# A change to a kernel

A Trainium2 kernel in Tile for eight cores. Each change is traced through the code before it is run; then its result is given, and at the end why.

## The inputs

From the reference program:

~~~python
kernel_name = 'mk_vit_tower_d1_tok_img512_r4_7d5888'
~~~

The reference program's inputs, by name, type and shape, before any split over the cores:

~~~text
x: bfloat16 [64, 3, 64, 64]
L0_tok_W: bfloat16 [128, 768]
L0_tok_b: bfloat16 [128]
L0_attn_Wq: bfloat16 [128, 128]
L0_attn_bq: bfloat16 [128]
L0_attn_Wk: bfloat16 [128, 128]
L0_attn_bk: bfloat16 [128]
L0_attn_Wv: bfloat16 [128, 128]
L0_attn_bv: bfloat16 [128]
L0_attn_Wo: bfloat16 [128, 128]
L0_attn_bo: bfloat16 [128]
L0_ffn_ln_g: bfloat16 [128]
L0_ffn_ln_b: bfloat16 [128]
L0_ffn_w_r: bfloat16 [8, 128]
L0_ffn_b_r: bfloat16 [8]
L0_ffn_W1: bfloat16 [8, 128, 512]
L0_ffn_b1: bfloat16 [8, 512]
L0_ffn_W2: bfloat16 [8, 512, 128]
L0_ffn_b2: bfloat16 [8, 128]
~~~

## The kernel

This version passes the check below.

~~~python
from contextlib import ExitStack
import math
from concourse import mybir
from concourse.libnrt import (
    PhysicalAddress,
    get_dma_mask_from_physical,
    logical_to_physical_core_id,
)
F32 = mybir.dt.float32
BF = mybir.dt.bfloat16
ACT = mybir.ActivationFunctionType
OP = mybir.AluOpType
AX = mybir.AxisListType
SCALE = 1.0 / 128.0**0.5
EPS = 1e-5
WARM = (4, 4, 4, 4, 4)
def _terms(v):
    out = []
    for _ in range(3):
        m, e = math.frexp(v)
        out.append(math.ldexp(int(m * 256), e - 8))
        v -= out[-1]
    return out
def input_shard_spec():
    return {"x": (("core_a", "core_b", "hbm"), None, None, None)}
def kernel(tc, ins, outs):
    nc = tc.nc
    with (
        tc.sbuf_pool(name="sb", bufs=1) as sb,
        tc.psum_pool(name="ps", bufs=1) as ps,
        tc.manual_schedule(),
    ):
        _body(nc, tc, sb, ps, ins, outs[0])
def _body(nc, tc, sb, ps, ins, out):
    def t(shape, name, dt=BF, **kw):
        return sb.tile(shape, dt, name=name, **kw)
    def mm(o, lhsT, rhs, start=False, stop=False):
        nc.tensor.matmul(o, lhsT, rhs, start=start, stop=stop, skip_group_check=True)
    def psum(name, tag, cols=128, dt=F32):
        return ps.tile([128, cols], dt, name=name, offset=2048 * tag)
    xa = t([96, 2, 512], "xa")
    W = [t([128, 384], f"tokW{g}") for g in range(2)]
    qkvo = t([128, 4, 128], "qkvo")
    W1 = t([128, 8, 512], "W1")
    W2 = t([128, 8, 4, 128], "W2")
    pad = t([128, 648], "pad")
    pad2 = t([128, 640], "pad2")
    ident = t([128, 128], "ident")
    cfill = t([128, 128], "cfill")
    cen = t([128, 128], "cen")
    cols = t([128, 2], "cols")
    nc.gpsimd.dma_start(out=W[1][:], in_=ins["L0_tok_W"][:, 384:768])
    xv = ins["x"][:, :, :, :].flatten().rearrange("(j p f) -> p j f", j=2, p=96)
    for j in range(2):
        nc.sync.dma_start(out=xa[:, j, :], in_=xv[:, j, :])
    nc.sync.dma_start(out=W[0][:], in_=ins["L0_tok_W"][:, 0:384])
    nc.scalar.preload_act_table_set("natural_log_exp_and_others")
    ones = t([128, 128], "ones")
    nc.vector.memset(ones[:], 1.0)
    nc.vector.memset(cfill[:], 1.0 - 1.0 / 128)
    nc.vector.memset(pad[:].bitcast(F32), 0.0)
    navg = t([128, 1], "navg")
    nc.vector.memset(navg[:], -1.0 / 128)
    avg = t([128, 128], "avg")
    nc.vector.memset(avg[:], 1.0 / 128)
    for i, n in ((1, "Wk"), (0, "Wq"), (2, "Wv"), (3, "Wo")):
        nc.sync.dma_start(out=qkvo[:, i, :], in_=ins["L0_attn_" + n][:, :])
    nc.gpsimd.affine_select(
        out=ident[:], in_=ones[:], pattern=[[-1, 128]], base=0, channel_multiplier=1,
        compare_op=OP.is_equal, fill=0.0,
    )
    nc.gpsimd.affine_select(
        out=cen[:], in_=cfill[:], pattern=[[-1, 128]], base=0, channel_multiplier=1,
        compare_op=OP.is_equal, fill=-1.0 / 128,
    )
    nc.gpsimd.dma_start(out=cols[:, 0:1], in_=ins["L0_tok_b"][:, None])
    mhalf = t([128, 1], "mhalf", F32)
    nc.gpsimd.memset(mhalf[:], -0.5)
    nc.gpsimd.dma_start(out=pad[0:1, 128:256], in_=ins["L0_attn_bq"][None, :])
    nc.gpsimd.memset(pad2[:].bitcast(F32), 0.0)
    nc.gpsimd.dma_start(out=pad[0:1, 256:384], in_=ins["L0_attn_bv"][None, :])
    nc.gpsimd.dma_start(out=pad2[0:8, 0:512], in_=ins["L0_ffn_b1"][:, :])
    def in_terms(name, v):
        m = t([128, 128], name)
        nc.gpsimd.memset(m[:].bitcast(F32), 0.0)
        for i, x in enumerate(_terms(v)):
            nc.gpsimd.memset(m[32 * i : 32 * i + 1, :], x)
        return m
    eps1 = in_terms("eps1", EPS)
    wkm = t([128, 9, 128], "wkm")
    nc.vector.memset(wkm[:].rearrange("p h d -> p (h d)").bitcast(F32), 0.0)
    perm = t([96, 3, 2, 4, 4], "perm")
    idv = ident[0:96, 0:96].rearrange("p (b c h f) -> p f c b h", b=4, c=3, h=4, f=2)
    for hf in range(2):
        nc.vector.tensor_copy(out=perm[:, :, hf], in_=idv[:, hf])
    permf = perm[:].rearrange("p c f b h -> p (c f b h)")
    Sel = t([128, 8, 8, 16], "Sel")
    nc.vector.tensor_copy(
        out=Sel[:], in_=ident[:].rearrange("p (b j) -> p b j", b=8)[:, :, None, :].broadcast_to([128, 8, 8, 16])
    )
    R = t([128, 8, 128], "R")
    nc.scalar.copy(out=R[:], in_=ident[:, 0:8, None].broadcast_to([128, 8, 128]))
    wkd = wkm[:].rearrange("p h d -> p (h d)").rearrange("p (h d) -> p h d", d=144)[:, :, 0:16]
    nc.gpsimd.tensor_copy(out=wkd, in_=qkvo[:, 1, :].rearrange("p (h d) -> p h d", h=8))
    Zq = t([128, 1152], "Zq")
    nc.gpsimd.memset(Zq[:].bitcast(F32), 0.0)
    blocks = t([128, 8, 16], "blocks")
    nc.gpsimd.affine_select(
        out=blocks[:], in_=ones[:].rearrange("p (h j) -> p h j", h=8), pattern=[[-16, 8], [0, 16]],
        base=0, channel_multiplier=1, compare_op=OP.is_ge, fill=0.0,
    )
    nc.gpsimd.affine_select(
        out=blocks[:], in_=blocks[:], pattern=[[16, 8], [0, 16]],
        base=15, channel_multiplier=-1, compare_op=OP.is_ge, fill=0.0,
    )
    blk = blocks[:].rearrange("p h j -> p (h j)")
    def load_W1(k):
        nc.sync.dma_start(
            out=W1[:, 4 * k : 4 * k + 4, :], in_=ins["L0_ffn_W1"][4 * k : 4 * k + 4].rearrange("e d f -> d e f")
        )
    def load_W2(k):
        nc.sync.dma_start(
            out=W2[:, 4 * k : 4 * k + 4, :, :],
            in_=ins["L0_ffn_W2"][4 * k : 4 * k + 4].rearrange("e (p c) d -> p e c d", c=4),
        )
    nc.sync.dma_start(out=pad[0:8, 512:640], in_=ins["L0_ffn_w_r"][:, :])
    nc.sync.dma_start(out=pad[8:9, 512:640], in_=ins["L0_ffn_ln_g"][None, :])
    nc.sync.dma_start(out=pad[9:10, 512:640], in_=ins["L0_ffn_ln_b"][None, :])
    load_W1(0)
    nc.sync.dma_start(out=pad[0:1, 640:648], in_=ins["L0_ffn_b_r"][None, :])
    nc.sync.dma_start(out=cols[:, 1:2], in_=ins["L0_attn_bo"][:, None])
    nc.sync.dma_start(out=pad[0:1, 0:128], in_=ins["L0_tok_b"][None, :])
    nc.sync.dma_start(out=pad[1:2, 0:128], in_=ins["L0_attn_bo"][None, :])
    load_W2(0)
    nc.sync.dma_start(out=pad2[0:8, 512:640], in_=ins["L0_ffn_b2"][:, :])
    b17 = t([128, 4], "b17")
    nc.sync.dma_start(out=b17[:], in_=ins["L0_ffn_b1"][7].rearrange("(p c) -> p c", c=4))
    load_W1(1)
    load_W2(1)
    eps2 = in_terms("eps2", EPS * EPS / (1.0 + EPS))
    with ExitStack() as stack:
        xap = t([96, 2, 4, 8, 16], "xap")
        xt = t([128, 6, 2, 2, 16, 2], "xt")
        Wc = t([128, 6, 128], "Wc")
        xT = [(psum("xT0", 1, 384), 0), (psum("xT1a", 2, 192), 0), (psum("xT1b", 0, 192), 2)]
        Wch = [W[k // 3][:, 128 * (k % 3) : 128 * (k % 3) + 128] for k in range(6)]
        KW = tuple((k, k + 1, tag) for k, tag in enumerate((3, 7, 4, 5, 1, 2)))
        Wcp = [psum(f"Wcp{g}", tag, 128 * (b - a)) for g, (a, b, tag) in enumerate(KW)]
        def xevac(j, par, eng):
            src, o = xT[j] if j == 0 else xT[1 + par]
            o = 192 * par if j == 0 else 0
            eng(
                out=xt[:, :, par, j].rearrange("p k t w -> p w k t"),
                in_=src[:, o : o + 192].rearrange("p (w k t) -> p w k t", w=2, k=6),
            )
        warm = psum("warm", 6, 512)
        for n in WARM:
            mm(warm[:, 0 : 128 * n], ones[:], ones[:, None, :].broadcast_to([128, n, 128]), start=True, stop=True)
        for j in range(2):
            pieces = (slice(0, 4),) if j == 0 else (slice(0, 4, 2), slice(1, 4, 2))
            for w in pieces:
                nc.vector.tensor_copy(
                    out=xap[:, j, w], in_=xa[:, j, :].rearrange("p (r w k) -> p w r k", r=8, w=4)[:, w]
                )
            for s in range(4):
                wp = 2 * (s % 2) + s // 2
                dst, o = (xT[0][0], 96 * s) if j == 0 else (xT[1 + s // 2][0], 96 * (s % 2))
                mm(dst[:, o : o + 96], xap[:, j, wp].rearrange("p r k -> p (r k)"), permf, start=(o == 0), stop=True)
        for g, (a, b, tag) in enumerate(KW):
            for k in range(a, b):
                mm(Wcp[g][:, 128 * (k - a) : 128 * (k - a) + 128], Wch[k], cen[:], start=(k == a), stop=True)
        def wevac(g, eng):
            a, b, _ = KW[g]
            eng(out=Wc[:, a:b, :].rearrange("p k d -> p (k d)"), in_=Wcp[g][:])
        xevac(0, 0, nc.scalar.copy)
        xevac(0, 1, nc.scalar.copy)
        xevac(1, 0, nc.vector.tensor_copy)
        xevac(1, 1, nc.scalar.copy)
        for k in range(6):
            wevac(k, nc.scalar.copy if k % 2 else nc.vector.tensor_copy)
        hcT = psum("hcT", 6)
        mm(hcT[:], cen[:], cols[:, 0:1].broadcast_to([128, 128]), start=True)
        xnat = [xt[:, k].rearrange("p r j t w -> p (j t w) r") for k in range(6)]
        xpos = [xt[:, k].rearrange("p r j t w -> p (r j t w)") for k in range(6)]
        for k in range(6):
            mm(hcT[:], Wc[:, k, :], xnat[k], stop=(k == 5))
        WTp = psum("WTp", 3, 768, BF)
        rs = t([128, 1], "rs", F32)
        nc.vector.tensor_reduce(out=rs[:], in_=qkvo[:, 3, :], axis=AX.X, op=OP.add)
        def halves(name, *tags):
            return [psum(f"{name}{i}", tag, 64) for i, tag in enumerate(tags)]
        def pair(name, dt=BF):
            return [t([128, 64], f"{name}{i}", dt) for i in range(2)]
        sq = pair("sq_")
        for i in range(2):
            nc.scalar.activation(out=sq[i][:], in_=hcT[:, 64 * i : 64 * i + 64], func=ACT.Square)
        KT = ((0, 48), (48, 80), (80, 128))
        kp = [psum("kp0", 1, 384), None, psum("kp2", 0, 384)]
        wb = psum("wb", 2, 6)
        for k in range(6):
            mm(wb[:, k : k + 1], Wch[k], navg[:], start=(k == 0), stop=True)
        def wtrans(ks):
            for k in ks:
                nc.tensor.transpose(WTp[:, 128 * k : 128 * k + 128], Wch[k], ident[:])
        wtrans(range(4))
        var = halves("var", 7, 4)
        for i in range(2):
            mm(var[i][:], eps1[:], ones[:, 0:64], start=True)
        for i in range(2):
            mm(var[i][:], avg[:], sq[i][:], stop=True)
        wtrans(range(4, 6))
        hcs = t([128, 128], "hcs")
        nc.vector.tensor_copy(out=hcs[:], in_=hcT[:])
        def heads(g, src):
            a, b = KT[g]
            n = b - a
            for h in range(8):
                mm(kp[g][:, n * h : n * h + n], wkm[:, h, :], src[:, a:b], start=(h == 0), stop=True)
        qp = psum("qp", 5)
        mm(qp[:], pad[:, 128:256], ones[:], start=True)
        heads(0, hcs)
        heads(2, hcs)
        wbs = t([128, 6], "wbs")
        nc.vector.tensor_copy(out=wbs[:], in_=wb[:])
        ms = t([128, 1], "ms", F32)
        nc.vector.tensor_scalar(out=ms[:], in0=rs[:], scalar1=-1.0 / 128, scalar2=None, op0=OP.mult)
        rb = pair("rb", F32)
        for i in range(2):
            nc.scalar.activation(out=var[i][:], in_=var[i][:], func=ACT.Ln)
        for i in range(2):
            nc.scalar.activation(out=rb[i][:], in_=var[i][:], func=ACT.Exp, scale=-0.5)
        Wt = t([128, 6, 128], "Wt")
        nc.scalar.copy(out=Wt[:].rearrange("p k d -> p (k d)"), in_=WTp[:])
        hnT = t([128, 128], "hnT")
        for i in range(2):
            o = 64 * i
            nc.vector.tensor_tensor(out=hnT[:, o : o + 64], in0=hcT[:, o : o + 64], in1=rb[i][:], op=OP.mult)
        kp[1] = psum("kp1", 2, 256)
        vt = psum("vt", 4)
        zeroed = psum("zeroed", 7, 512)
        mm(zeroed[:], Zq[:, 16:144], R[:, 0:4].rearrange("p e t -> p (e t)"), start=True)
        mm(vt[:], ones[:], pad[:, 256:384], start=True)
        mm(qp[:], qkvo[:, 0, :], hnT[:], stop=True)
        heads(1, hnT)
        mm(vt[:], hnT[:], qkvo[:, 2, :], stop=True)
        gbp = psum("gbp", 5, 128, BF)
        zqv = Zq[:].rearrange("p (b t) -> p b t", t=144)[:, :, 0:16]
        nc.scalar.copy(out=zqv, in_=qp[:].rearrange("p (b t) -> p b t", b=8))
        hps = {}
        O = {}
        TAG = (1, 6, 4, 5, 2, 3, 0, 7)
        def bias1(e, cs=range(4), less=0):
            if e in (2, 4) and e not in hps:
                pair = psum(f"hp{e}", TAG[e], 1024)
                hps[e, e + 1] = pair
                hps[e], hps[e + 1] = pair[:, 0:512], pair[:, 512:1024]
            elif e not in hps:
                hps[e] = psum(f"hp{e}", TAG[e], 512)
            for c in cs:
                n = 128 - less if c == 3 else 128
                mm(hps[e][:, 128 * c : 128 * c + n], pad2[:, c:512:4], R[:, e, 0:n], start=(c == 0))
        bias1(0, (0, 1))
        nc.tensor.transpose(gbp[:], pad[:, 512:640], ident[:])
        Kg = [t([128, (b - a) // 16, 8, 16], f"K{g}") for g, (a, b) in enumerate(KT)]
        vs = t([128, 128], "vs")
        def kviews(g):
            return (
                Kg[g][:].rearrange("p b h j -> p h b j"),
                kp[g][:].rearrange("p (h b j) -> p h b j", h=8, j=16),
            )
        for g in (0, 2):
            a, b = KT[g]
            o, i = kviews(g)
            r = rb[a // 64][:, a % 64 : a % 64 + b - a].rearrange("p (b j) -> p b j", j=16)[:, None].broadcast_to([128, 8, (b - a) // 16, 16])
            nc.vector.tensor_tensor(out=o, in0=i, in1=r, op=OP.mult)
        o, i = kviews(1)
        nc.scalar.copy(out=o, in_=i)
        nc.scalar.copy(out=vs[:], in_=vt[:])
        wbB = t([128, 6, 128], "wbB")
        nc.gpsimd.tensor_copy(out=wbB[:], in_=wbs[:, :, None].broadcast_to([128, 6, 128]))
        WoC = t([128, 128], "WoC")
        nc.gpsimd.tensor_scalar(out=WoC[:], in0=qkvo[:, 3, :], scalar1=ms[:], scalar2=None, op0=OP.add)
        gbt = t([128, 10], "gbt", F32)
        nc.scalar.copy(out=gbt[:], in_=gbp[:, 0:10])
        gw = t([128, 8], "gw")
        nc.gpsimd.tensor_copy(out=gw[:], in_=gbt[:, 0:8])
        every = t([128, 4, 256], "every")
        nc.gpsimd.memset(every[:].rearrange("p r d -> p (r d)").bitcast(F32), 0.0)
        cc = stack.enter_context(
            tc.collective(replica_groups=[list(range(8))], shared_outs=[every[:]], sems=1)
        )
        Kb = [
            Kg[g][:, b].rearrange("p h j -> p (h j)") for g, (lo, hi) in enumerate(KT) for b in range((hi - lo) // 16)
        ]
        VT = ((3, 5), (5, 8), (0, 3))
        vp = [psum("vp0", 2, 256), psum("vp1", 3, 384), psum("vp2", 4, 384)]
        Vg = [t([128, hi - lo, 128], f"V{g}") for g, (lo, hi) in enumerate(VT)]
        Vb = {lo + b: Vg[g][:, b, :] for g, (lo, hi) in enumerate(VT) for b in range(hi - lo)}
        def vrep(g):
            lo, hi = VT[g]
            for b in range(lo, hi):
                mm(
                    vp[g][:, (b - lo) * 128 : (b - lo) * 128 + 128], Sel[:, b].rearrange("p h j -> p (h j)"), vs[:],
                    start=(b == lo), stop=True,
                )
        def vmask(g, src):
            n = VT[g][1] - VT[g][0]
            nc.vector.tensor_tensor(
                out=Vg[g][:], in0=src.rearrange("p (b d) -> p b d", b=n),
                in1=blk[:, None, :].broadcast_to([128, n, 128]), op=OP.mult,
            )
        sC = psum("sC", 6)
        def scores(bs):
            for b in bs:
                mm(sC[:], Zq[:, 128 * b : 128 * b + 128], Kb[b], start=(b == 0), stop=(b == 7))
        scores((0, 1, 2))
        scores((3, 4))
        scores((5, 6, 7))
        sT = [zeroed[:, 0:64], psum("sT1", 5, 64)]
        for g in range(3):
            vrep(g)
        for b in range(8):
            o = 16 * (b % 4)
            mm(sT[b // 4][:, o : o + 16], Kb[b], Zq[:, 144 * b : 144 * b + 16], start=(b == 4))
        Vr = [t([128, 256], "Vr0"), t([128, 384], "Vr1")]
        for g in range(2):
            nc.scalar.copy(out=Vr[g][:], in_=vp[g][:])
        nm = t([128, 8], "nm")
        nc.vector.tensor_reduce(
            out=nm[:], in_=sC[:].rearrange("p (h j) -> p h j", h=8), axis=AX.X, op=OP.max, negate=True
        )
        nmb = t([128, 8, 16], "nmb")
        nc.vector.tensor_copy(out=nmb[:], in_=nm[:, :, None].broadcast_to([128, 8, 16]))
        vmask(2, vp[2][:])
        vmask(0, Vr[0][:])
        vmask(1, Vr[1][:])
        bias1(0, (2, 3))
        for i in range(2):
            mm(sT[i][:], nmb[:].rearrange("p h j -> p (h j)"), ident[:, 64 * i : 64 * i + 64], stop=True)
        P = pair("P")
        for i in range(2):
            nc.scalar.activation(out=P[i][:], in_=sT[i][:], func=ACT.Exp, scale=SCALE)
        x1 = psum("x1", 0)
        mm(x1[:], ones[:], pad[:, 0:128], start=True)
        for k in range(3):
            mm(x1[:], xpos[k], Wt[:, k, :])
        hT2 = halves("hT2_", 2, 3)
        for c in range(2):
            for i in range(2):
                mm(hT2[i][:], cen[:], cols[:, c : c + 1].broadcast_to([128, 64]), start=(c == 0))
        def embed(w, ks):
            for k in ks:
                for i in range(2):
                    mm(hT2[i][:], w[:, k, :], xnat[k][:, 32 * i : 32 * i + 32])
        den = [psum("den0", 6, 64), zeroed[:, 64:128]]
        at = halves("at", 5, 4)
        def denom(i):
            mm(den[i][:], blk, P[i][:], start=(i == 0), stop=True)
        def attend(i):
            for b in range(4 * i, 4 * i + 4):
                o = 16 * (b % 4)
                mm(at[i][:, o : o + 16], Vb[b], P[i][:, o : o + 16], start=(o == 0), stop=(o == 48))
        embed(Wt, range(1))
        denom(0)
        embed(Wt, range(1, 2))
        denom(1)
        attend(0)
        embed(Wt, range(2, 6))
        attend(1)
        embed(wbB, range(6))
        var2 = [psum("var2_0", 6, 64), zeroed[:, 128:192]]
        rd = pair("rd", F32)
        for i in range(2):
            nc.scalar.activation(out=den[i][:], in_=den[i][:], func=ACT.Ln)
        for i in range(2):
            nc.scalar.activation(out=rd[i][:], in_=den[i][:], func=ACT.Exp, scale=-1.0)
        for i in range(2):
            mm(var2[i][:], eps2[:], ones[:, 0:64], start=(i == 0))
        A = pair("A")
        Ap = t([128, 2, 64], "Ap")
        for i in range(2):
            nc.vector.tensor_tensor(out=A[i][:], in0=at[i][:], in1=rd[i][:], op=OP.mult)
            nc.scalar.copy(
                out=Ap[:, :, 32 * i : 32 * i + 32], in_=A[i][:].rearrange("p (m r) -> p r m", r=2)
            )
        mm(hT2[0][:], WoC[:], A[0][:], stop=True)
        mm(x1[:], xpos[3], Wt[:, 3, :])
        mm(hT2[1][:], WoC[:], A[1][:], stop=True)
        for k in range(4, 6):
            mm(x1[:], xpos[k], Wt[:, k, :])
        io = t([128, 8], "io", F32)
        nc.gpsimd.iota(io[:], pattern=[[1, 8]], base=0, channel_multiplier=0, allow_small_or_imprecise_dtypes=True)
        sq2 = pair("sq2_")
        hg = t([128, 128], "hg", F32)
        for i in range(2):
            nc.scalar.activation(out=sq2[i][:], in_=hT2[i][:], func=ACT.Square)
        for i in range(2):
            nc.vector.tensor_scalar(
                out=hg[:, 64 * i : 64 * i + 64], in0=hT2[i][:], scalar1=gbt[:, 8:9], scalar2=None, op0=OP.mult
            )
        bias1(2, (0, 1))
        mm(x1[:], Ap[:].rearrange("p r m -> p (r m)"), qkvo[:, 3, :], stop=True)
        mm(var2[0][:], avg[:], sq2[0][:], stop=True)
        bias1(2, (2,))
        mm(var2[1][:], avg[:], sq2[1][:], stop=True)
        bias1(2, (3,))
        bias1(3)
        bias1(4)
        rb2 = t([128, 128], "rb2", F32)
        for i in range(2):
            nc.scalar.activation(out=var2[i][:], in_=var2[i][:], func=ACT.Ln, scale=1.0 + EPS)
        for i in range(2):
            nc.scalar.activation(out=rb2[:, 64 * i : 64 * i + 64], in_=var2[i][:], func=ACT.Exp, scale=-0.5)
        nc.scalar.preload_act_table_set("gelu_and_others")
        bias1(1)
        bias1(6, less=8)
        bias1(5, (0, 1, 2))
        st = t([128, 6], "st", F32)
        mv = t([128, 2], "mv", F32)
        nc.vector.bn_stats(out=st[:], in_=x1[:])
        x1s = t([128, 128], "x1s", F32)
        nc.vector.tensor_copy(out=x1s[:], in_=x1[:])
        va = t([128, 1], "va", F32)
        ry = t([128, 1], "ry", F32)
        z = t([128, 128], "z", F32)
        gbf = t([128, 128], "gbf")
        nc.gpsimd.memset(gbf[:], 0.0)
        nc.vector.tensor_tensor(
            out=z[:].rearrange("p (r m) -> p m r", r=2), in0=hg[:].rearrange("p (m r) -> p m r", r=2),
            in1=rb2[:].rearrange("p (m r) -> p m r", r=2), op=OP.mult,
        )
        nc.vector.bn_aggr(out=mv[:], in_=st[:])
        h2 = t([128, 128], "h2")
        nc.vector.tensor_scalar(out=h2[:], in0=z[:], scalar1=gbt[:, 9:10], scalar2=None, op0=OP.add)
        nc.vector.tensor_scalar(out=va[:], in0=mv[:, 1:2], scalar1=EPS, scalar2=None, op0=OP.add)
        nc.gpsimd.tensor_tensor(out=ry[:], in0=va[:], in1=mhalf[:], op=OP.pow)
        ry1 = t([128, 1], "ry1", F32)
        mr = t([128, 1], "mr", F32)
        nc.gpsimd.tensor_scalar(out=ry1[:], in0=ry[:], scalar1=1.0, scalar2=None, op0=OP.add)
        nc.gpsimd.tensor_tensor(out=mr[:], in0=ry[:], in1=mv[:, 0:1], op=OP.mult)
        acc = t([128, 9, 128], "acc", F32)
        res = t([128, 128], "res", F32)
        nc.gpsimd.tensor_scalar(
            out=res[:], in0=x1s[:], scalar1=ry1[:], scalar2=mr[:], op0=OP.mult, op1=OP.subtract
        )
        h2l = t([128, 128], "h2l")
        nc.vector.scalar_tensor_tensor(
            out=h2l[:], in0=z[:], scalar=gbt[:, 9:10], in1=h2[:], op0=OP.add, op1=OP.subtract
        )
        hps[7] = zeroed
        nc.vector.tensor_copy(
            out=hps[7][:].rearrange("p (c t) -> p c t", c=4), in_=b17[:, :, None].broadcast_to([128, 4, 128])
        )
        lg = hps[6][:, 504:512]
        mm(lg, ones[:], pad[:, 640:648])
        hids = {}
        def up(e):
            for c in range(4):
                mm(hps[e][:, 128 * c : 128 * c + 128], W1[:, e, c::4], h2[:], stop=True)
        def gelu(es, parts):
            src = hps[es]
            es = es if isinstance(es, tuple) else (es,)
            cs = []
            c0 = 0
            for n in parts:
                h = t([128, n, 128], f"hid{es[0]}_{c0}")
                cs += [h[:, c, :] for c in range(n)]
                nc.scalar.activation(
                    out=h[:].rearrange("p c t -> p (c t)"), in_=src[:, 128 * c0 : 128 * (c0 + n)], func=ACT.Gelu
                )
                c0 += n
            for i, e in enumerate(es):
                hids[e] = cs[4 * i : 4 * i + 4]
        up(0)
        bias1(5, (3,))
        gelu(0, (4,))
        up(1)
        mm(lg, h2[:], gw[:])
        mm(lg, h2l[:], gw[:], stop=True)
        gelu(1, (4,))
        top = t([128, 8], "top", F32)
        nc.vector.max(out=top[:], in_=lg)
        hs = t([128, 1], "hs", F32)
        nc.vector.tensor_tensor(out=hs[:], in0=top[:, 0:1], in1=top[:, 1:2], op=OP.add)
        idx = t([128, 8], "idx", mybir.dt.uint32)
        nc.vector.max_index(out=idx[:], in_max=top[:], in_values=lg)
        nc.vector.scalar_tensor_tensor(
            out=lg, in0=hs[:].broadcast_to([128, 8]), scalar=-0.5, in1=lg, op0=OP.mult, op1=OP.add
        )
        th = t([128, 8], "th", F32)
        up(2)
        up(3)
        nc.scalar.activation(out=th[:], in_=lg, func=ACT.Tanh)
        gelu((2, 3), (8,))
        gt = t([128, 2, 8], "gt", F32)
        nc.vector.tensor_tensor(
            out=gt[:], in0=io[:, None, :].broadcast_to([128, 2, 8]), in1=idx[:, 0:2, None].broadcast_to([128, 2, 8]),
            op=OP.is_equal,
        )
        sel = t([128, 8], "sel", F32)
        nc.vector.tensor_tensor(out=sel[:], in0=gt[:, 0, :], in1=gt[:, 1, :], op=OP.add)
        nc.vector.tensor_copy(out=lg, in_=hps[6][:, 496:504])
        selh = t([128, 8], "selh", F32)
        nc.vector.tensor_scalar(out=selh[:], in0=sel[:], scalar1=0.5, scalar2=None, op0=OP.mult)
        gate = t([128, 8], "gate", F32)
        nc.vector.scalar_tensor_tensor(out=gate[:], in0=th[:], scalar=1.0, in1=selh[:], op0=OP.add, op1=OP.mult)
        nc.gpsimd.tensor_copy(out=gbf[:, 0:8], in_=gate[:])
        osb = t([128, 128], "osb")
        def down(e):
            O[e] = psum(f"o{e}", (1, 6, 5, 1, 6, 2, 3, 5)[e])
            for c in range(4):
                mm(O[e][:], hids[e][c], W2[:, e, c, :], start=(c == 0), stop=(c == 3))
        def gated(e, out, in1):
            nc.vector.scalar_tensor_tensor(
                out=out, in0=O[e][:], scalar=gate[:, e : e + 1], in1=in1, op0=OP.mult, op1=OP.add
            )
        down(0)
        up(4)
        up(5)
        gelu((4, 5), (8,))
        gated(0, acc[:, 0, :], res[:])
        down(1)
        nc.vector.tensor_scalar(out=acc[:, 1, :], in0=O[1][:], scalar1=gate[:, 1:2], scalar2=None, op0=OP.mult)
        up(6)
        gelu(6, (4,))
        gTp = psum("gTp", 4, 128, BF)
        nc.tensor.transpose(gTp[:], gbf[:], ident[:])
        gT = t([128, 128], "gT")
        nc.vector.tensor_copy(out=gT[:], in_=gTp[:])
        down(2)
        gated(2, acc[:, 2, :], acc[:, 0, :])
        down(3)
        gated(3, acc[:, 3, :], acc[:, 1, :])
        up(7)
        gelu(7, (3, 1))
        b2p = psum("b2p", 4)
        mm(b2p[:], gT[:], pad2[:, 512:640], start=True, stop=True)
        nc.vector.tensor_tensor(out=acc[:, 8, :], in0=b2p[:], in1=acc[:, 2, :], op=OP.add)
        down(4)
        gated(4, acc[:, 4, :], acc[:, 3, :])
        down(5)
        gated(5, acc[:, 5, :], acc[:, 8, :])
        down(6)
        ends = t([128, 2, 128], "ends")
        gated(6, ends[:, 0, :], acc[:, 4, :])
        down(7)
        gated(7, ends[:, 1, :], acc[:, 5, :])
        nc.vector.tensor_tensor(out=osb[:], in0=ends[:, 0, :], in1=ends[:, 1, :], op=OP.add)
        for arm in tc.SwitchCoreId([mybir.EngineType.Pool], n=128):
            rank = arm.logical % 8
            phys = [
                logical_to_physical_core_id(arm.logical - rank + r, arm.node_id_4, trn_type="TRN2") for r in range(8)
            ]
            assert phys[rank] == arm.pa.phys
            pa = PhysicalAddress.from_phys(phys[0], node_id=arm.node_id_4)
            mask = get_dma_mask_from_physical(phys[rank], phys[0])
            p0 = 64 * (rank % 2)
            for k in range(2):
                cc.remote_dma(
                    every[p0 : p0 + 64, rank // 2, 128 * k : 128 * k + 128], osb[64 * k : 64 * k + 64, :],
                    remote_sem=cc.sems[0], pid=pa.pnc, routing_id=pa.rid, dma_engine_mask=mask,
                )
            if rank == 0:
                total = sum(2 * bin(get_dma_mask_from_physical(p, phys[0])).count("1") for p in phys)
                cc.wait_inc(cc.sems[0], total, acquire=[every[:]])
    ov = out.rearrange("b n d -> (b n d)").rearrange("(r p f) -> p r f", p=128, f=256)
    nc.sync.dma_start(out=ov, in_=every[:])
~~~

## The check

Each version is built for the chip and then run in the instruction-level simulator with its race detector on. The run must end, and the outputs must be finite and agree with the reference within bounds. A version can fail by a data race, a semaphore race, a deadlock, NaN or inf, wrong values, a read of memory that it has not written, or a refusal by the build. The simulator fills memory that was never written with NaN and refuses most reads of bytes that still belong to an earlier tile. Tile gives a tile its slot at its first write; tiles of one tag take their slots in the order in which the code first writes them, while other ready work may be reordered; a deadlock over slots is found when the kernel is built.

## Change 1, to the kernel above

~~~diff
--- before.py
+++ after.py
@@ -391,12 +391,12 @@
         io = t([128, 8], "io", F32)
         nc.gpsimd.iota(io[:], pattern=[[1, 8]], base=0, channel_multiplier=0, allow_small_or_imprecise_dtypes=True)
         sq2 = pair("sq2_")
-        hg = t([128, 128], "hg", F32)
+        hg = pair("hg", F32)
         for i in range(2):
             nc.scalar.activation(out=sq2[i][:], in_=hT2[i][:], func=ACT.Square)
         for i in range(2):
             nc.vector.tensor_scalar(
-                out=hg[:, 64 * i : 64 * i + 64], in0=hT2[i][:], scalar1=gbt[:, 8:9], scalar2=None, op0=OP.mult
+                out=hg[i][:], in0=hT2[i][:], scalar1=gbt[:, 8:9], scalar2=None, op0=OP.mult
             )
         bias1(2, (0, 1))
         mm(x1[:], Ap[:].rearrange("p r m -> p (r m)"), qkvo[:, 3, :], stop=True)
@@ -406,15 +406,15 @@
         bias1(2, (3,))
         bias1(3)
         bias1(4)
-        rb2 = t([128, 128], "rb2", F32)
+        rb2 = pair("rb2_", F32)
         for i in range(2):
             nc.scalar.activation(out=var2[i][:], in_=var2[i][:], func=ACT.Ln, scale=1.0 + EPS)
         for i in range(2):
-            nc.scalar.activation(out=rb2[:, 64 * i : 64 * i + 64], in_=var2[i][:], func=ACT.Exp, scale=-0.5)
+            nc.scalar.activation(out=rb2[i][:], in_=var2[i][:], func=ACT.Exp, scale=-0.5)
         nc.scalar.preload_act_table_set("gelu_and_others")
         bias1(1)
         bias1(6, less=8)
-        bias1(5, (0, 1, 2))
+        bias1(5, (0, 1))
         st = t([128, 6], "st", F32)
         mv = t([128, 2], "mv", F32)
         nc.vector.bn_stats(out=st[:], in_=x1[:])
@@ -422,16 +422,22 @@
         nc.vector.tensor_copy(out=x1s[:], in_=x1[:])
         va = t([128, 1], "va", F32)
         ry = t([128, 1], "ry", F32)
-        z = t([128, 128], "z", F32)
+        z = t([128, 2, 2, 32], "z", F32)
         gbf = t([128, 128], "gbf")
         nc.gpsimd.memset(gbf[:], 0.0)
-        nc.vector.tensor_tensor(
-            out=z[:].rearrange("p (r m) -> p m r", r=2), in0=hg[:].rearrange("p (m r) -> p m r", r=2),
-            in1=rb2[:].rearrange("p (m r) -> p m r", r=2), op=OP.mult,
-        )
+        for i in range(2):
+            nc.vector.tensor_tensor(
+                out=z[:, i].rearrange("p r m -> p m r"), in0=hg[i][:].rearrange("p (m r) -> p m r", r=2),
+                in1=rb2[i][:].rearrange("p (m r) -> p m r", r=2), op=OP.mult,
+            )
+        h2 = t([128, 128], "h2")
+        def by_half(x):
+            return x[:].rearrange("p (r i m) -> p i r m", r=2, i=2)
+        for i in range(2):
+            nc.vector.tensor_scalar(
+                out=by_half(h2)[:, i], in0=z[:, i], scalar1=gbt[:, 9:10], scalar2=None, op0=OP.add
+            )
         nc.vector.bn_aggr(out=mv[:], in_=st[:])
-        h2 = t([128, 128], "h2")
-        nc.vector.tensor_scalar(out=h2[:], in0=z[:], scalar1=gbt[:, 9:10], scalar2=None, op0=OP.add)
         nc.vector.tensor_scalar(out=va[:], in0=mv[:, 1:2], scalar1=EPS, scalar2=None, op0=OP.add)
         nc.gpsimd.tensor_tensor(out=ry[:], in0=va[:], in1=mhalf[:], op=OP.pow)
         ry1 = t([128, 1], "ry1", F32)
@@ -445,7 +451,7 @@
         )
         h2l = t([128, 128], "h2l")
         nc.vector.scalar_tensor_tensor(
-            out=h2l[:], in0=z[:], scalar=gbt[:, 9:10], in1=h2[:], op0=OP.add, op1=OP.subtract
+            out=by_half(h2l), in0=z[:], scalar=gbt[:, 9:10], in1=by_half(h2), op0=OP.add, op1=OP.subtract
         )
         hps[7] = zeroed
         nc.vector.tensor_copy(
@@ -472,7 +478,7 @@
             for i, e in enumerate(es):
                 hids[e] = cs[4 * i : 4 * i + 4]
         up(0)
-        bias1(5, (3,))
+        bias1(5, (2, 3))
         gelu(0, (4,))
         up(1)
         mm(lg, h2[:], gw[:])
~~~

### Trace

1. The diff, in its order.
- `hg` becomes `pair("hg", F32)`: tiles `hg0` and `hg1`, [128, 64] fp32. The two writes go to `hg[i][:]`.
- `rb2` becomes `pair("rb2_", F32)`: tiles `rb2_0` and `rb2_1`. The two Exp writes go there.
- `bias1(5, (0, 1, 2))` becomes `bias1(5, (0, 1))`, and later `bias1(5, (3,))` becomes `bias1(5, (2, 3))`. This moves one TensorE matmul on bank 3.
- `z` becomes [128, 2, 2, 32] fp32. One multiply becomes two, and the add that makes `h2` becomes two, through the view `by_half`.
- `bn_aggr` now follows the `h2` adds.
- `h2l` is made through `by_half(h2l)`, `z[:]` and `by_half(h2)`.

2. Names. `pair` makes `f"{name}{i}"`, which gives `hg0`, `hg1`, `rb2_0` and `rb2_1`. The earlier `pair("rb", F32)` gave `rb0` and `rb1`; `var2_0` and `sq2_0` differ as well. No printed tile collides. In bytes per partition, 512 for `hg` becomes 2 × 256, the same holds for `rb2`, and `z` stays at 512. Space does not grow.

3. Is any old whole-tile use of `hg` or `rb2` left? `hg` was read only in the z multiply, now `hg[i][:]`. `rb2` was read only there, now `rb2[i][:]`. Both halves are written in loops over `range(2)` above the reader. Every reader was renamed.

4. Does the new `z` hold the right elements? Before, `z` position r·64 + m took `hg` column 2m + r, with m from 0 to 63. Now, for half i, `hg[i]` is column block 64i to 64i+63, and local column 2m' + r goes to z[i, r, m'], with m' from 0 to 31. Global column 64i + 2m' + r equals 2(32i + m') + r, so m = 32i + m'. Trips: i=0, r=0, m'=0 is column 0. For i=0, r=1, m'=31 it is column 63, m=31. For i=1, r=0, m'=0 it is column 64, m=32. For i=1, r=1, m'=31 it is column 127, m=63.

5. Does `h2` come back in the old order? `by_half` splits 128 as `(r i m)`, so position is 64r + 32i + m'. With m = 32i + m' that is 64r + m, the old position. The last element, i=1, r=1, m'=31, lands at 127. The two adds write positions {0–31, 64–95} and {32–63, 96–127}: all 128 columns, none twice. `up` and `mm(lg, h2[:], gw[:])` therefore see the same values.

6. Shapes of the small operations. z multiply: out `z[:, i]` viewed "p m r" is [128, 32, 2] with strides 1 and 32; both inputs are [128, 32, 2] with strides 2 and 1. h2 add: out [128, 2, 32] with strides 64 and 1, input contiguous. Each has two free dimensions, like the old multiply. All operands are in SBUF starting at partition 0, so no two-quadrant case arises.

7. Is the `h2l` operand legal? `by_half(h2l)` and `by_half(h2)` are [128, 2, 2, 32] with free strides 32, 64 and 1. The outer pair cannot merge (64·2 ≠ 32), so three free dimensions remain; `z[:]` is contiguous. The instruction is `scalar_tensor_tensor` with a pointer scalar. A three-tensor `tensor_tensor` with three unmerged free dimensions already appears in the `Kg` multiply, out `"p b h j -> p h b j"`. The Trainium skill says the three-tensor layout holds three 3-D patterns and no immediate; it does not give the layout for an instruction that also carries a scalar. Every older `scalar_tensor_tensor` here has one free dimension. This therefore stays the open risk: a scalar field beside three 3-D patterns might not fit, and no printed line settles it.

8. Values of `h2l`. At [i, r, m'], (z + gbt[:, 9:10]) − h2 uses position 64r + 32i + m' for both `h2` and `h2l`. This is the old residual, bf16 as before, and `mm(lg, h2l[:], gw[:], stop=True)` reads it in matching order.

9. The moved bias matmul. `hps[4, 5]` is `psum("hp4", 2, 1024)`, 4096 bytes at offset 4096, so `hps[5]` is bank 3. `bias1(5, (0, 1))` issues c=0 with `start=True`, clearing the bank's written bits, then c=1. Columns 256–511 still have clear bits. Does anything set them before the later c=2 and c=3? Between lie `up(0)` on hp0 (bank 1) and the VectorE write to `hps[7]`, which is `zeroed` in bank 7. Nothing printed writes bank 3, so c=2 and c=3 overwrite, as the skill says of a clear bit. `up(5)` then adds to all four blocks, after both bias calls on the in-order TensorE, and `gelu((4, 5), (8,))` reads after that.

10. Bank 3 held `hT2_1` before. Its readers, the Square and the `hg` multiply, precede `bias1(4)` and `bias1(5, …)` in the code, and Tile tracks that dependency as before. The delayed matmul only comes later. That closes the collision question.

11. Waits and cycles under `manual_schedule`. VectorE order: `bn_stats`, `x1s`, two z multiplies, two h2 adds, `bn_aggr`, `va`. Each z multiply needs `rb2[i]` from ScalarE, which needs `var2[i]` from matmuls issued before. `bn_aggr` needs only `st`, written earlier, and GpSimd's pow waits on `va`, still before `h2l`. TensorE's `up(0)` waits for both h2 writes, and neither depends on the moved bias. No cycle forms.

12. First reads. `z[:]` in `h2l` follows both multiplies, which fill 2 × 64 columns. `by_half(h2)` follows both adds. No byte is read unwritten.

13. Weighing. Values, banks, order and coverage all close. The riskiest new access is `out=by_half(h2l)`, with three unmerged free dimensions beside a scalar; the nearest support is the three-dimensional `tensor_tensor` on `Kg`, which is not the same instruction. A build refusal there is the main alternative. With no printed rule against it, the forecast is a pass.

Verdict before the run: it passes the check (chance of passing: 62 in 100).

### Result

The version was refused by the build.

~~~text
AssertionError: scalar_tensor_tensor: in1 lowers to [[128, 128], [32, 2], [64, 2], [1, 32]], which has 3 free dimensions of more than one element; the compiler back end takes at most two besides the partition dimension (contiguous dimensions merge: slice or rearrange the operand so that they do, or issue one scalar_tensor_tensor per outer index) (the compiler back end: "ScalarTensorTensor instruction requires 2D or 3D inputs")
~~~

## Trying a fix

Step 7 found this fault and left it open. The message settles it: `in1=by_half(h2)` lowers to free dimensions [32, 2], [64, 2], [1, 32], which are i, r and m' there. The back end takes two at most. `out=by_half(h2l)` has the same shape, so one instruction per half i is needed.

~~~diff
--- before.py
+++ after.py
@@ -451,7 +451,9 @@
         )
         h2l = t([128, 128], "h2l")
-        nc.vector.scalar_tensor_tensor(
-            out=by_half(h2l), in0=z[:], scalar=gbt[:, 9:10], in1=by_half(h2), op0=OP.add, op1=OP.subtract
-        )
+        for i in range(2):
+            nc.vector.scalar_tensor_tensor(
+                out=by_half(h2l)[:, i], in0=z[:, i], scalar=gbt[:, 9:10], in1=by_half(h2)[:, i],
+                op0=OP.add, op1=OP.subtract,
+            )
         hps[7] = zeroed
         nc.vector.tensor_copy(
~~~

For each i, `by_half(h2)[:, i]` and the matching output have free dimensions [64, 2] and [1, 32], and `z[:, i]` is one contiguous run of 64, so the limit of two holds. The two writes cover all 128 columns of `h2l` before `mm(lg, h2l[:], gw[:], stop=True)`. The halves of `h2` are already added with the same view. The remaining risk is a later refusal or race that this build error hid, such as one from the split matmuls on bank 3. Chance of passing: 88 in 100.

The patched version passed the check.

The run confirms that the two halves of `h2l` build and pass with the moved bias matmul and the split tiles; the patched version was not run on a chip. The patch cures the fault and gives up only the single residual instruction. The cause's "is needed" is too strong: the message also allows "slice or rearrange the operand", and splitting over r would also keep the limit: `by_half(h2)[:, :, r]` merges to one run of 64, and `z[:, :, r]` keeps two free dimensions.

## Why change 1 failed

The rule is the one in the build's message: `scalar_tensor_tensor` takes at most two free dimensions besides the partition dimension. Two neighbouring dimensions merge only where the outer step equals the inner step times the inner count. Before the change `h2l[:]`, `z[:]` and `h2[:]` were contiguous [128, 128] tiles, so each operand merged to one free dimension.

On a chip. The build refuses this version, so no program exists and nothing reaches a chip.

The trace in hindsight. Step 7 reached the right operand and its count, but then turned to `tensor_tensor` on `Kg` and left the point as "no printed line settles it". That comparison was never shown to carry over: `Kg` is written by an instruction without a scalar. Two signs noted in step 7 left a refusal open: every older `scalar_tensor_tensor` in the kernel has one free dimension, and the refused one carries a pointer scalar besides its three tensors. Neither proves the limit of two. Step 13 then made the doubt a pass, "With no printed rule against it", which uses the absence of a rule as a reason.

The deciding counts of steps 4, 5 and 9 hold: the column map, the positions and bank 3. Step 9's list of what lies between the two bias calls leaves out `mm(lg, ones[:], pad[:, 640:648])`; that matmul writes bank 0, so the conclusion stands. The passing run of the patched version showed no second fault.

To carry over. When a tile is viewed in a new order for a `scalar_tensor_tensor`, merge the free dimensions of every operand by stride: the builder takes at most two, even where a `tensor_tensor` with three passes.
